# A change to a kernel

A Trainium2 kernel in Tile for eight cores. Each change is traced through the code before it is run; then its result is given, and at the end why.

## The inputs

From the reference program:

~~~python
kernel_name = 'mk_conv_preact_d2_conv_nchw64_d5a6e7'
~~~

The reference program's inputs, by name, type and shape, before any split over the cores:

~~~text
x: bfloat16 [8, 64, 256, 256]
L0_conv_w_LL: bfloat16 [64, 64]
L0_conv_b_LL: bfloat16 [64]
L0_conv_w_LH: bfloat16 [64, 64]
L0_conv_b_LH: bfloat16 [64]
L0_conv_w_HL: bfloat16 [64, 64]
L0_conv_b_HL: bfloat16 [64]
L0_conv_w_HH: bfloat16 [64, 64]
L0_conv_b_HH: bfloat16 [64]
L1_conv_weights1: bfloat16 [64, 64, 32, 32]
L1_conv_weights2: bfloat16 [64, 64, 32, 32]
~~~

## The kernel

This version passes the check below.

~~~python
import math
import ml_dtypes
import numpy as np
from concourse import bass, mybir
from concourse.libnrt import ArmIdentity
from concourse.kernels.custom_comms.operand import get_peer_info
_CORES = ("core_a", "core_b", "hbm")
_RANK_ARM = {a.logical: a for a in (ArmIdentity(k, n=128) for k in range(128))}
BF = mybir.dt.bfloat16
F32 = mybir.dt.float32
ALU = mybir.AluOpType
ACT = mybir.ActivationFunctionType
NB = 8
XR = 6
def input_shard_spec():
    return {
        "x": (None, None, _CORES, None),
        "L1_conv_weights1": (None, None, None, _CORES),
        "L1_conv_weights2": (None, None, None, _CORES),
    }
def _tables():
    n = np.arange(256)
    end = (n == 0) | (n == 255)
    eps_n = np.where(end, 1.0, 2.0)
    low = np.arange(32)
    kk = np.concatenate([low, 224 + low])
    eps_k = np.where((kk == 0) | (kk == 255), 1.0, 2.0)
    cos_l = np.cos(np.pi * n[:, None] * low[None, :] / 255.0)
    cos_k = np.cos(np.pi * n[:, None] * kk[None, :] / 255.0)
    dwf = eps_n[:, None] * cos_l
    dw = np.stack([dwf, dwf[n ^ 1]], 1).reshape(2, 128, 64).transpose(1, 0, 2)
    b01 = np.stack([dwf[0::2].sum(0), dwf[1::2].sum(0)])
    b3 = np.concatenate([-b01.sum(0, keepdims=True), b01]).reshape(3, 8, 4).transpose(0, 2, 1)
    b3 = np.repeat(b3[:, :, :, None], 16, 3).reshape(3, 512).astype(np.float32)
    dh = (eps_n[:, None] * cos_k).reshape(128, 2, 64)
    ck = (cos_k * eps_k[None, :]).T.reshape(2, 2, 16, 128, 2).transpose(1, 0, 2, 4, 3)
    cl = (cos_l * np.where(low == 0, 1.0, 2.0)[None, :]).T
    bf = ml_dtypes.bfloat16
    sgn = np.array([1.0, -1.0])
    mix = np.zeros((2, 64, 2, 2, 2, 64), np.float32)
    bc = np.zeros((4, 2, 3), np.float32)
    for s2 in range(2):
        for a in range(2):
            for eh in range(2):
                for ew in range(2):
                    mix[s2, :, a, eh, ew, :] = 0.25 * sgn[s2 * eh] * sgn[a * ew] * np.eye(64)
                    bc[2 * a + s2, eh, 1 + ew] = 0.5 * sgn[s2 * eh] * sgn[a * ew]
    w1 = np.zeros((128, 774), np.float32)
    w1[:, 0:512] = mix.reshape(128, 512)
    w1[:, 512:640] = np.eye(128)
    w1[:4, 640:646] = bc.reshape(4, 6)
    w2 = np.zeros((128, 640), np.float32)
    w1[:, 646:774] = dw.reshape(128, 128)
    w2[:, 0:128] = dh.reshape(128, 128)
    w2[:64, 128:384] = ck.reshape(64, 256)
    w2[:32, 384:640] = cl
    f = np.zeros((128, 132), np.float32)
    p = np.arange(128)
    f[:, 0:128] = ((p[:, None] % 64) // 2 == (p[None, :] % 64) // 2)
    for q in range(128):
        if q % 32 < 16:
            f[q, 128 + q % 2] = 1.0 / 32.0
            f[q, 130 + q % 2] = 1.0 / (32.0 * 4096.0)
    dc = np.zeros((8, 128, 1), np.float32)
    dc[0, :64, 0] = 510.0 * 510.0
    return w1.astype(bf), w2.astype(bf), f, dc, b3
def kernel(tc, ins, outs):
    nc = tc.nc
    out = outs[0]
    x = ins["x"]
    pid = nc.partition_id()
    t_w1, t_w2, t_f, t_dc, t_b3 = _tables()
    d_w1 = nc.inline_tensor(t_w1, name="tab_w1")
    d_w2 = nc.inline_tensor(t_w2, name="tab_w2")
    d_f = nc.inline_tensor(t_f, name="tab_f")
    d_b3 = nc.inline_tensor(t_b3, name="tab_b3")
    d_dc = nc.inline_tensor(t_dc, name="tab_dc")
    with (
        tc.tile_pool(name="cst", bufs=1) as cst,
        tc.tile_pool(name="wk", bufs=2) as wk,
        tc.tile_pool(name="one", bufs=1) as one,
        tc.tile_pool(name="pb", bufs=2, space=bass.MemoryType.PSUM) as pb,
        tc.tile_pool(name="ps", bufs=2, space=bass.MemoryType.PSUM) as ps,
    ):
        w1t = cst.tile([128, 774], BF, name="w1t")
        w2t = cst.tile([128, 640], BF, name="w2t")
        fc = cst.tile([128, 132], F32, name="fc")
        dcm = cst.tile([128, 1], F32, name="dcm")
        wl1 = cst.tile([128, 64, 128], BF, name="wl1")
        wm = cst.tile([128, 2, 128], F32, name="wm")
        wsum = cst.tile([128, 128], F32, name="wsum")
        bconst = cst.tile([128, 2], F32, name="bconst")
        wn = cst.tile([128, 2, 64], BF, name="wn")
        eps_t = cst.tile([128, 1], F32, name="eps_t")
        b4 = cst.tile([4, 64], BF, name="b4")
        csrc = cst.tile([1, 64], BF, name="csrc")
        cdst = cst.tile([8, NB, 64], BF, name="cdst")
        xb = [cst.tile([128, 16, 256], BF, name=f"xb{i}") for i in range(XR)]
        slots_d = cst.tile([128, 3, 4096], BF, name="slots_d")
        slots_x = [cst.tile([128, 4, 4096], BF, name=f"slots_x{i}") for i in range(2)]
        sg = [cst.tile([128, 2, 128], F32, name=f"sg{i}") for i in range(2)]
        yr = [cst.tile([128, 4, 2, 64], BF, name=f"yr{i}") for i in range(4)]
        b3 = cst.tile([3, 512], F32, name="b3")
        bc3 = cst.tile([3, 128], F32, name="bc3")
        mr3 = [cst.tile([128, 3], F32, name=f"mr3{i}") for i in range(2)]
        gall = [cst.tile([128, 16, 2, 64], BF, name=f"gall{i}") for i in range(3)]
        tz = [cst.tile([128, 64, 2, 2], BF, name=f"tz{i}") for i in range(2)]
        acc = [cst.tile([128, 2, 8], F32, name=f"acc{i}") for i in range(2)]
        mix = w1t[:, 0:512].rearrange("p (a e f) -> p a e f", a=2, e=2)
        idb = w1t[:, 512:640]
        bcf = w1t[0:4, 640:646].rearrange("p (h d) -> p h d", h=2)
        dw = w1t[:, 646:774].rearrange("p (c l) -> p c l", c=2)
        dh = w2t[:, 0:128].rearrange("p (d k) -> p d k", d=2)
        ck = w2t[0:64, 128:384].rearrange("p (d u) -> p d u", d=2)
        cl = w2t[:, 384:640]
        gm = fc[:, 0:128]
        wmode = wl1
        def load_x(b, n=1):
            t = xb[b % XR]
            s = 16 // n
            for j in range(n):
                for d in range(2):
                    nc.sync.dma_start(
                        out=t[64 * d : 64 * d + 64, s * j : s * j + s],
                        in_=x[b].rearrange("c (u d) w -> d c u w", d=2)[d][:, s * j : s * j + s],
                    )
        nc.gpsimd.memset(eps_t[:], 1e-5)
        warm = cst.tile([128, 1], F32, name="warm")
        nc.scalar.activation(out=warm[:], in_=eps_t[:], func=ACT.Sqrt)
        load_x(0, 2)
        for s, nm in enumerate("LL LH HL HH".split()):
            nc.gpsimd.dma_start(out=wn[64 * (s % 2) : 64 * (s % 2) + 64, s // 2], in_=ins["L0_conv_w_" + nm][:, :])
            nc.gpsimd.dma_start(out=b4[s : s + 1, :], in_=ins["L0_conv_b_" + nm][:].rearrange("(p o) -> p o", p=1))
        nc.gpsimd.dma_start(out=dcm[:], in_=d_dc[bass.ds(pid, 1), :, :].rearrange("r p o -> p (r o)"))
        nc.sync.dma_start(out=fc[:], in_=d_f[:, :])
        nc.sync.dma_start(out=w1t[:], in_=d_w1[:, :])
        nc.sync.dma_start(out=b3[:], in_=d_b3[:, :])
        load_x(1, 2)
        nc.sync.dma_start(out=w2t[:], in_=d_w2[:, :])
        def behind(ap):
            nc.sync.keepalive_nop([nc.sync.lower_ap(ap)])
        raw = [xb[XR - 2], xb[XR - 1]]
        prev = w2t[:]
        for o in range(2):
            for h, nm in enumerate(("L1_conv_weights1", "L1_conv_weights2")):
                behind(prev)
                prev = raw[o][64 * h : 64 * h + 64]
                nc.sync.dma_start(out=prev, in_=ins[nm][:, 32 * o : 32 * o + 32].rearrange("i o k l -> i o (k l)"))
        for b in range(2, XR - 2):
            for d in range(2):
                behind(prev)
                prev = xb[b][64 * d : 64 * d + 64]
                nc.sync.dma_start(out=prev, in_=x[b].rearrange("c (u d) w -> d c u w", d=2)[d])
        for i in range(2):
            nc.gpsimd.memset(tz[i][:], 0.0)
            nc.gpsimd.memset(acc[i][:], 0.0)
            nc.gpsimd.memset(mr3[i][:], 0.0)
        nc.gpsimd.memset(csrc[:], 0.0)
        for i in range(3):
            nc.vector.memset(gall[i][:], 0.0)
        recv = [t[:] for t in (slots_d, *slots_x, *sg, *yr, *gall, cdst)]
        with (
            tc.collective(replica_groups=[list(range(8))], shared_outs=recv, sems=10 * NB) as cc,
            tc.manual_schedule(engines={mybir.EngineType.PE, mybir.EngineType.DVE, mybir.EngineType.Activation, mybir.EngineType.Pool, mybir.EngineType.SP}),
        ):
            e1, e2, ey, e3, ec, ls, pd0, pd1, px0, px1 = (cc.sems[i * NB : (i + 1) * NB] for i in range(10))
            flight = []
            def stats_send(st, b, which, sem):
                pst = ps.tile([128, 512], F32, name="sm")
                nc.tensor.matmul(pst[0:2, 0:128], lhsT=st[:], rhs=gm, start=True, stop=True)
                so = wk.tile([2, 128], F32, name=f"so{which}")
                nc.vector.tensor_copy(out=so[:], in_=pst[0:2, 0:128])
                q = 32 * (b % 4)
                dst = sg[which][q : q + 16, b // 4, :]
                n = cc.remote_dma_broadcast_einops(dst, so[:], remote_sem=sem, repeat="R p f -> S (R p) f")
                cc.wait_inc(sem, n, acquire=[dst])
            def stats_recv(b, which):
                q = 32 * (b % 4)
                pst = ps.tile([128, 512], F32, name="sm")
                sel = fc[q : q + 16, 128 + 2 * which : 130 + 2 * which]
                nc.tensor.matmul(pst[:, 0:2], lhsT=sg[which][q : q + 16, b // 4, :], rhs=sel, start=True, stop=True)
                ms = wk.tile([128, 2], F32, name=f"ms{which}")
                nc.vector.tensor_copy(out=ms[:], in_=pst[:, 0:2])
                r = wk.tile([128, 1], F32, name=f"r{which}")
                nc.vector.scalar_tensor_tensor(out=r[:], in0=ms[:, 0:1], scalar=ms[:, 0:1], in1=ms[:, 1:2], op0=ALU.mult, op1=ALU.subtract)
                nc.vector.tensor_scalar(out=r[:], in0=r[:], scalar1=0.0, scalar2=None, op0=ALU.min)
                nc.scalar.activation(out=r[:], in_=r[:], func=ACT.Sqrt, bias=eps_t[:], scale=-1.0)
                nc.vector.reciprocal(out=r[:], in_=r[:])
                return ms, r
            def spectrum(b):
                t = xb[b % XR]
                sp = spec[b] = wk.tile([128, 2, 4, 8, 16], BF, name="spec", bufs=3)
                for uh in range(2):
                    xts = []
                    for wc in range(2):
                        xt = one.tile([128, 8, 128], BF, name="xt", bufs=4)
                        xts.append(xt)
                        pt = pb.tile([128, 8, 128], BF, name="pt")
                        for u in range(8):
                            nc.tensor.transpose(pt[:, u], t[:, 8 * uh + u, 128 * wc : 128 * wc + 128], idb)
                        if wc and b:
                            nc.vector.tensor_copy(out=xt[:], in_=pt[:])
                        else:
                            nc.scalar.copy(out=xt[:], in_=pt[:])
                        yield
                    pd_ = ps.tile([128, 512], F32, name="sm")
                    pv = pd_[:].rearrange("p (u f) -> p u f", u=8)
                    for u in range(8):
                        for wc in range(2):
                            nc.tensor.matmul(pv[:, u], lhsT=xts[wc][:, u, :], rhs=dw[:, wc], start=wc == 0, stop=wc == 1)
                    for i in range(2):
                        nc.scalar.copy(
                            out=sp[:, i, :, :, 8 * uh : 8 * uh + 8],
                            in_=pd_[:].rearrange("p (u t s j) -> p t j s u", u=8, t=2, s=8)[:, i])
                    yield
            def s1(b):
                t = xb[b % XR]
                st6 = wk.tile([128, 8, 6], F32, name="st6")
                for i in range(8):
                    nc.vector.bn_stats(out=st6[:, i, :], in_=t[:, 2 * i : 2 * i + 2, :].rearrange("p u w -> p (u w)"))
                    yield
                st = wk.tile([128, 2], F32, name="st1")
                nc.vector.bn_aggr(out=st[:], in_=st6[:].rearrange("p a b -> p (a b)"))
                nc.vector.scalar_tensor_tensor(out=st[:, 1:2], in0=st[:, 0:1], scalar=st[:, 0:1], in1=st[:, 1:2], op0=ALU.mult, op1=ALU.add)
                stats_send(st, b, 0, e1[b])
                yield
            def prep_weights():
                pst = ps.tile([128, 512], F32, name="sm")
                pw = pst[:, 0:256].rearrange("p (e h o) -> p e h o", e=2, h=2)
                for dy in range(2):
                    for eh in range(2):
                        for a in range(2):
                            nc.tensor.matmul(pw[64 * dy : 64 * dy + 64, :, eh ^ dy, :], lhsT=wn[:, a, :], rhs=mix[:, a, eh, :], start=a == 0, stop=a == 1)
                for h in range(2):
                    nc.tensor.matmul(pst[64 * h : 64 * h + 64, 256:258], lhsT=b4[:], rhs=bcf[:, h, 1:3], start=True, stop=True)
                    nc.tensor.matmul(pst[0:3, 384 + 64 * h : 448 + 64 * h], lhsT=bcf[:, h, :], rhs=b4[:], start=True, stop=True)
                nc.scalar.copy(out=wm[:].rearrange("p a b -> p (a b)"), in_=pst[:, 0:256])
                nc.scalar.copy(out=bconst[:], in_=pst[:, 256:258])
                nc.scalar.copy(out=bc3[:], in_=pst[0:3, 384:512])
                nc.gpsimd.tensor_tensor(out=wsum[:], in0=wm[:, 0], in1=wm[:, 1], op=ALU.add)
            def s2(b):
                t = xb[b % XR]
                ms, r = stats_recv(b, 0)
                yield
                a = wk.tile([128, 2, 128], BF, name="a")
                nc.vector.tensor_scalar(out=a[:], in0=wm[:], scalar1=r[:], scalar2=None, op0=ALU.mult)
                mr = mr3[b % 2]
                nc.vector.tensor_tensor(out=mr[:, 0:1], in0=ms[:, 0:1], in1=r[:], op=ALU.mult)
                pst = ps.tile([128, 512], F32, name="sm")
                nc.tensor.matmul(pst[:, 0:1], lhsT=wsum[:], rhs=mr[:, 0:1], start=True, stop=True)
                nc.tensor.matmul(pst[0:3, 128:256], lhsT=mr[:], rhs=wsum[:], start=True, stop=True)
                mwr = wk.tile([128, 1], F32, name="mwr")
                nc.vector.tensor_copy(out=mwr[:], in_=pst[:, 0:1])
                bias = wk.tile([128, 2], F32, name="bias")
                nc.vector.tensor_scalar(out=bias[:], in0=bconst[:], scalar1=mwr[:], scalar2=None, op0=ALU.subtract)
                row = wk.tile([3, 128], F32, name="row")
                nc.vector.tensor_tensor(out=row[:], in0=pst[0:3, 128:256], in1=bc3[:], op=ALU.add)
                ac = acc[b % 2]
                def group(g):
                    xv = t[:, 4 * g : 4 * g + 4, :].rearrange("p u (v d) -> p d u v", d=2)
                    bigs = [pb.tile([128, 512], F32, name="big", bufs=4) for _ in range(2)]
                    for dx in range(2):
                        for k in range(2):
                            nc.tensor.matmul(bigs[dx][:], lhsT=a[:, dx ^ k, :], rhs=xv[:, k], start=k == 0, stop=(k == 1 and dx == 0))
                        if dx:
                            nc.tensor.matmul(bigs[dx][:], lhsT=idb, rhs=xv[:, dx], start=False, stop=True)
                    for dx in range(2):
                        src = bigs[dx][:].rearrange("p (u v) -> p u v", u=4)
                        ao = ac[:, 0, 2 * g + dx : 2 * g + dx + 1]
                        if dx:
                            nc.scalar.activation(out=xv[:, dx], in_=src, func=ACT.Identity, bias=bias[:, dx : dx + 1], scale=1.0, accum_out=ao)
                        else:
                            nc.vector.scalar_tensor_tensor(out=xv[:, dx], in0=src, scalar=bias[:, dx : dx + 1], in1=xv[:, dx], op0=ALU.add, op1=ALU.add, accum_out=ao)
                def square(g):
                    junk = one.tile([128, 1024], BF, name="junk")
                    v = t[:, 4 * g : 4 * g + 4, :].rearrange("p u w -> p (u w)")
                    if b == 0 and g % 2:
                        nc.vector.scalar_tensor_tensor(out=junk[:], in0=v, scalar=1.0, in1=v, op0=ALU.mult, op1=ALU.mult, accum_out=ac[:, 1, g : g + 1])
                    else:
                        nc.scalar.activation(out=junk[:], in_=v, func=ACT.Square, accum_out=ac[:, 1, g : g + 1])
                yield
                group(0)
                yield
                group(1)
                square(0)
                yield
                sp = spec[b]
                py = ps.tile([128, 512], F32, name="sm")
                for j in range(4):
                    o = py[:, 128 * j : 128 * j + 128]
                    z0, z1 = (sp[:, i, j].rearrange("p s u -> p (s u)") for i in range(2))
                    nc.tensor.matmul(o, lhsT=z0, rhs=a[:, 0, :], start=True, stop=False)
                    nc.tensor.matmul(o, lhsT=z1, rhs=a[:, 1, :], start=False, stop=False)
                    nc.tensor.matmul(o, lhsT=z0, rhs=idb, start=False, stop=False)
                    nc.tensor.matmul(o, lhsT=b3[:, 128 * j : 128 * j + 128], rhs=row[:], start=False, stop=True)
                ys = wk.tile([128, 512], BF, name="ys")
                nc.vector.tensor_copy(out=ys[:], in_=py[:])
                n = cc.remote_dma_broadcast_einops(
                    yr[b % 4][:].rearrange("p j d o -> p (j d o)"), ys[:], remote_sem=ey[b],
                    rearrange="R (S u) f -> S (R u) f", sizes={"S": 8, "u": 16})
                cc.wait_inc(ey[b], n, acquire=[yr[b % 4][:]])
                square(1)
                yield
                group(2)
                yield
                group(3)
                square(2)
                yield
                square(3)
                st = wk.tile([128, 2], F32, name="st2")
                nc.vector.tensor_reduce(out=st[:], in_=ac[:], op=ALU.add, axis=mybir.AxisListType.X)
                stats_send(st, b, 1, e2[b])
                yield
            def s3(b):
                y = yr[b % 4]
                ms, r = stats_recv(b, 1)
                yield
                pst = ps.tile([128, 512], F32, name="sm")
                for l in range(4):
                    for h in range(2):
                        for d in range(2):
                            nc.tensor.matmul(
                                pst[64 * h : 64 * h + 64, 32 * l : 32 * l + 32],
                                lhsT=y[:, l, d, :], rhs=dh[:, d, 32 * h : 32 * h + 32],
                                start=d == 0, stop=d == 1)
                md = wk.tile([128, 1], F32, name="md")
                nc.vector.tensor_tensor(out=md[:], in0=ms[:, 0:1], in1=dcm[:], op=ALU.mult)
                z = tz[b % 2]
                zv = z[:].rearrange("p (k l) m h -> p k l m h", l=4)
                for h in range(2):
                    q = slice(64 * h, 64 * h + 64)
                    src = pst[q, 0:128].rearrange("p (l m k) -> p k l m", l=4, m=2)
                    nc.vector.tensor_scalar(out=zv[q, :, :, :, h], in0=src, scalar1=r[q], scalar2=None, op0=ALU.mult)
                nc.vector.tensor_scalar(out=z[0:64, 0, 0, 0:1], in0=pst[0:64, 0:1], scalar1=md[0:64], scalar2=r[0:64], op0=ALU.subtract, op1=ALU.mult)
                yield
                pf = ps.tile([128, 512], F32, name="sm")
                for m in range(64):
                    nc.tensor.matmul(pf[:, 4 * m : 4 * m + 4], lhsT=wmode[:, m, :], rhs=z[:, m].rearrange("p m h -> p (m h)"), start=True, stop=True)
                f = wk.tile([128, 4, 4, 16], BF, name="f")
                nc.vector.tensor_copy(out=f[:], in_=pf[:, 0:256].rearrange("p (k l j) -> p l j k", k=16, l=4))
                yield
                ptt = pb.tile([128, 8, 128], BF, name="pt")
                for l in range(4):
                    nc.tensor.transpose(ptt[0:64, l, :], f[:, l].rearrange("p j k -> p (j k)"), idb)
                ft = wk.tile([64, 4, 64], BF, name="ft")
                tv = ptt[:, 0:4, :].rearrange("p l (o m) -> p m l o", m=2)
                nc.vector.tensor_copy(out=ft[0:32], in_=tv[0:32, 0])
                nc.scalar.copy(out=ft[32:64], in_=tv[32:64, 1])
                yield
                pg = ps.tile([128, 512], F32, name="sm")
                gs = wk.tile([128, 2, 4, 64], BF, name="gs")
                for d in range(2):
                    nc.tensor.matmul(pg[:, 256 * d : 256 * d + 256], lhsT=ck[:, d, :], rhs=ft[:].rearrange("p l o -> p (l o)"), start=True, stop=True)
                nc.scalar.copy(out=gs[:, 0].rearrange("p l o -> p (l o)"), in_=pg[:, 0:256])
                nc.vector.tensor_copy(out=gs[:, 1].rearrange("p l o -> p (l o)"), in_=pg[:, 256:512])
                ga = gall[b % 3]
                if b:
                    nc.gpsimd.keepalive_nop([nc.gpsimd.lower_ap(gall[(b - 1) % 3][0:32])])
                if b >= 2:
                    nc.gpsimd.clobber_nop([nc.gpsimd.lower_ap(gall[(b + 1) % 3][0:32])])
                n = 0
                for d in range(2):
                    n += cc.remote_dma_broadcast_einops(
                        ga[0:32, :, d, :], gs[:, d], remote_sem=e3[b],
                        rearrange="R (S u) l o -> S (R l) u o", sizes={"S": 8, "u": 16})
                cc.wait_inc(e3[b], n, acquire=[ga[0:32]])
                yield
            def s4(b):
                t = xb[b % XR]
                ga = gall[b % 3]
                for g in range(4):
                    for h in range(2):
                        big = pb.tile([128, 2, 256], F32, name="big", bufs=4)
                        for i in range(2):
                            u = 4 * g + 2 * h + i
                            if h:
                                nc.tensor.matmul(big[:, i, :], lhsT=idb, rhs=t[:, u, :], start=True, stop=False)
                            nc.tensor.matmul(big[:, i, :], lhsT=ga[:, u].rearrange("p d o -> p (d o)"), rhs=cl, start=h == 0, stop=True)
                        dst = t[:, 4 * g + 2 * h : 4 * g + 2 * h + 2, :]
                        if h:
                            nc.scalar.copy(out=dst, in_=big[:])
                        else:
                            nc.vector.tensor_tensor(out=dst, in0=big[:], in1=dst, op=ALU.add)
                    yield
            def credit(b):
                nc.gpsimd.clobber_nop([nc.gpsimd.lower_ap(slots_d[:]), nc.gpsimd.lower_ap(slots_x[b % 2][:])])
                n = cc.remote_dma_broadcast_einops(cdst[:, b, :], csrc[:], remote_sem=ec[b], repeat="R p f -> S (R p) f")
                cc.wait_inc(ec[b], n, acquire=[cdst[:, b, :]])
                nc.gpsimd.clobber_nop([nc.gpsimd.lower_ap(cdst[:, b, :])])
            def write(b, src, r, u0, u1):
                us = 0.091 * (u1 - u0)
                for d in range(2):
                    ahead, k = 0.0, len(flight)
                    while k and ahead < 3.0:
                        k -= 1
                        ahead += flight[k][1]
                    if ahead >= 3.0 and k:
                        nc.sync.clobber_nop([nc.sync.lower_ap(flight[k - 1][0])])
                    dst = out[b].rearrange("o (r u d) w -> r d o u w", r=8, d=2)[r, d][:, u0:u1]
                    part = src[64 * d : 64 * d + 64]
                    flight.append((part, us))
                    nc.sync.dma_start(out=dst, in_=part, cond=pid == 0)
            def peer(base, r):
                return get_peer_info(_RANK_ARM[base + r].pa, _RANK_ARM[base].pa)
            def sent(b, r, base):
                cc.wait_inc(ls[b], 2 * peer(base, r).peer_dma_mask.bit_count(), acquire_for_writing=[xb[b % XR][:]], block_collective=True)
            def send(b, h):
                t = xb[b % XR]
                flat = t[:].rearrange("p u w -> p (u w)")
                sx = slots_x[b % 2]
                w = slice(2048 * h, 2048 * h + 2048)
                sd, px = (pd0, pd1)[h][b], (px0, px1)[h][b]
                for arm in tc.SwitchCoreId([mybir.EngineType.Pool], n=128):
                    r = arm.logical % 8
                    base = arm.logical - r
                    if r:
                        if h == 0 and b >= 2:
                            sent(b - 2, r, base)
                        p = peer(base, r)
                        dst, sem = (slots_d[:, r - 1, w], sd) if r < 4 else (sx[:, r - 4, w], px)
                        cc.remote_dma(dst, flat[:, w], remote_sem=sem, local_sem=ls[b], pid=p.peer_pid, routing_id=p.peer_routing_id, dma_engine_mask=p.peer_dma_mask)
                    else:
                        got = [sum(peer(base, q).peer_dma_mask.bit_count() for q in qs) for qs in (range(1, 4), range(4, 8))]
                        cc.wait_inc(sd, got[0], acquire=[slots_d[:, :, w]])
                        cc.wait_inc(px, got[1], acquire=[sx[:, :, w]])
            def writes(b):
                t = xb[b % XR]
                sx = slots_x[b % 2]
                def part(tile, i, h):
                    return tile[:, i, 2048 * h : 2048 * h + 2048].rearrange("p (u w) -> p u w", u=8)
                for h in range(2):
                    write(b, t[:, 8 * h : 8 * h + 8], 0, 8 * h, 8 * h + 8)
                for h in range(2):
                    for r in range(1, 4):
                        write(b, part(slots_d, r - 1, h), r, 8 * h, 8 * h + 8)
                    if b == 0:
                        for r in range(4, 8):
                            write(b, part(sx, r - 4, h), r, 8 * h, 8 * h + 8)
                if b:
                    for h in range(2):
                        for r in range(4, 8):
                            write(b, part(sx, r - 4, h), r, 8 * h, 8 * h + 8)
            spec = [None] * NB
            def spread():
                for o in range(2):
                    v = raw[o][:].rearrange("p u w -> p (u w)").rearrange("p (c q) -> p q c", q=64)
                    for i in range(8):
                        dst, src = wl1[:, 8 * i : 8 * i + 8, 64 * o : 64 * o + 64], v[:, 8 * i : 8 * i + 8]
                        if i % 2:
                            nc.scalar.copy(out=dst, in_=src)
                        else:
                            nc.gpsimd.tensor_copy(out=dst, in_=src)
                            yield
            def tail(b):
                if 2 <= b and b - 2 + XR < NB:
                    load_x(b - 2 + XR)
                writes(b)
            gens = {k: [f(b) for b in range(NB)] for k, f in (("bn", s1), ("sp", spectrum), ("s2", s2), ("s3", s3), ("s4", s4))}
            gens["sw"] = [spread()]
            def go(k, b, n=1):
                if b < len(gens[k]):
                    for _ in range(n):
                        next(gens[k][b], None)
            def slots(*rows):
                for row in rows:
                    for item in row:
                        if callable(item):
                            item()
                        else:
                            go(*item)
            go("bn", 0, 4)
            go("sp", 0, 2)
            go("bn", 0, 4)
            go("sp", 0, 3)
            go("bn", 0)
            prep_weights()
            go("sp", 0)
            slots(
                [("bn", 1), ("sp", 1)],
                [("bn", 1), ("sp", 1), ("sw", 0)],
                [("s2", 0), ("sw", 0)],
                [("s2", 0), ("sp", 1), ("sw", 0)],
                [("s2", 0), ("sw", 0)],
                [("s2", 0), ("bn", 1), ("sw", 0)],
                [("s2", 0), ("sp", 1)],
                [("s2", 0), ("bn", 1), ("sp", 1)],
                [("s2", 0), ("bn", 1), ("sw", 0)],
                [("s2", 0), ("bn", 1), ("sp", 1), ("sw", 0)],
                [("bn", 1, 3), ("sw", 0, 2)],
            )
            for b in range(XR - 2, XR):
                load_x(b)
            for b in range(NB):
                n = b + 1
                m = b + 2
                slots(
                    [("s2", n), ("sp", m), ("s3", b), ("bn", m)],
                    [("s3", b), ("s2", n), ("sp", m), ("bn", m)],
                    [("s3", b), ("s2", n), ("bn", m)],
                    [("s3", b), ("s2", n), ("sp", m), ("bn", m)],
                    [("s3", b), ("s2", n), ("bn", m)],
                    [("s2", n), ("sp", m), ("bn", m)],
                    [("s2", n), ("sp", m), ("bn", m)],
                    [("s4", b), ("bn", m, 2)],
                    [("s2", n), ("s4", b), (lambda: b and credit(b)), (lambda: send(b, 0)), ("sp", m)],
                    [("s4", b)],
                    [("s4", b), (lambda: send(b, 1)), (lambda: tail(b))],
                )
            for arm in tc.SwitchCoreId([mybir.EngineType.Pool], n=128):
                r = arm.logical % 8
                if r:
                    for b in range(NB - 2, NB):
                        sent(b, r, arm.logical - r)
~~~

## The check

Each version is built for the chip and then run in the instruction-level simulator with its race detector on. The run must end, and the outputs must be finite and agree with the reference within bounds. A version can fail by a data race, a semaphore race, a deadlock, NaN or inf, wrong values, a read of memory that it has not written, or a refusal by the build. The simulator fills memory that was never written with NaN and refuses most reads of bytes that still belong to an earlier tile. Tile gives a tile its slot at its first write; tiles of one tag take their slots in the order in which the code first writes them, while other ready work may be reordered; a deadlock over slots is found when the kernel is built.

## Change 1, to the kernel above

~~~diff
--- before.py
+++ after.py
@@ -29,51 +29,50 @@
     cos_k = np.cos(np.pi * n[:, None] * kk[None, :] / 255.0)
     dwf = eps_n[:, None] * cos_l
     dw = np.stack([dwf, dwf[n ^ 1]], 1).reshape(2, 128, 64).transpose(1, 0, 2)
-    b01 = np.stack([dwf[0::2].sum(0), dwf[1::2].sum(0)])
-    b3 = np.concatenate([-b01.sum(0, keepdims=True), b01]).reshape(3, 8, 4).transpose(0, 2, 1)
-    b3 = np.repeat(b3[:, :, :, None], 16, 3).reshape(3, 512).astype(np.float32)
     dh = (eps_n[:, None] * cos_k).reshape(128, 2, 64)
     ck = (cos_k * eps_k[None, :]).T.reshape(2, 2, 16, 128, 2).transpose(1, 0, 2, 4, 3)
     cl = (cos_l * np.where(low == 0, 1.0, 2.0)[None, :]).T
     bf = ml_dtypes.bfloat16
     sgn = np.array([1.0, -1.0])
     mix = np.zeros((2, 64, 2, 2, 2, 64), np.float32)
-    bc = np.zeros((4, 2, 3), np.float32)
+    bc = np.zeros((4, 2, 2), np.float32)
     for s2 in range(2):
         for a in range(2):
             for eh in range(2):
                 for ew in range(2):
                     mix[s2, :, a, eh, ew, :] = 0.25 * sgn[s2 * eh] * sgn[a * ew] * np.eye(64)
-                    bc[2 * a + s2, eh, 1 + ew] = 0.5 * sgn[s2 * eh] * sgn[a * ew]
+                    bc[2 * a + s2, eh, ew] = 0.5 * sgn[s2 * eh] * sgn[a * ew]
     w1 = np.zeros((128, 774), np.float32)
     w1[:, 0:512] = mix.reshape(128, 512)
     w1[:, 512:640] = np.eye(128)
-    w1[:4, 640:646] = bc.reshape(4, 6)
+    w1[:4, 640:644] = bc.reshape(4, 4)
     w2 = np.zeros((128, 640), np.float32)
     w1[:, 646:774] = dw.reshape(128, 128)
     w2[:, 0:128] = dh.reshape(128, 128)
     w2[:64, 128:384] = ck.reshape(64, 256)
     w2[:32, 384:640] = cl
-    f = np.zeros((128, 132), np.float32)
+    f = np.zeros((128, 260), np.float32)
     p = np.arange(128)
     f[:, 0:128] = ((p[:, None] % 64) // 2 == (p[None, :] % 64) // 2)
     for q in range(128):
         if q % 32 < 16:
             f[q, 128 + q % 2] = 1.0 / 32.0
             f[q, 130 + q % 2] = 1.0 / (32.0 * 4096.0)
-    dc = np.zeros((8, 128, 1), np.float32)
+    same = (p[:, None] % 64) == (p[None, :] % 64)
+    f[:, 132:260] = 255.0 * 255.0 * same * np.where((p[:, None] >= 64) & (p[None, :] >= 64), -1.0, 1.0)
+    dc = np.zeros((8, 128, 2), np.float32)
+    dc[0, :, 1] = 1.0
     dc[0, :64, 0] = 510.0 * 510.0
-    return w1.astype(bf), w2.astype(bf), f, dc, b3
+    return w1.astype(bf), w2.astype(bf), f, dc
 def kernel(tc, ins, outs):
     nc = tc.nc
     out = outs[0]
     x = ins["x"]
     pid = nc.partition_id()
-    t_w1, t_w2, t_f, t_dc, t_b3 = _tables()
+    t_w1, t_w2, t_f, t_dc = _tables()
     d_w1 = nc.inline_tensor(t_w1, name="tab_w1")
     d_w2 = nc.inline_tensor(t_w2, name="tab_w2")
     d_f = nc.inline_tensor(t_f, name="tab_f")
-    d_b3 = nc.inline_tensor(t_b3, name="tab_b3")
     d_dc = nc.inline_tensor(t_dc, name="tab_dc")
     with (
         tc.tile_pool(name="cst", bufs=1) as cst,
@@ -84,8 +83,8 @@
     ):
         w1t = cst.tile([128, 774], BF, name="w1t")
         w2t = cst.tile([128, 640], BF, name="w2t")
-        fc = cst.tile([128, 132], F32, name="fc")
-        dcm = cst.tile([128, 1], F32, name="dcm")
+        fc = cst.tile([128, 260], F32, name="fc")
+        dcm = cst.tile([128, 2], F32, name="dcm")
         wl1 = cst.tile([128, 64, 128], BF, name="wl1")
         wm = cst.tile([128, 2, 128], F32, name="wm")
         wsum = cst.tile([128, 128], F32, name="wsum")
@@ -100,15 +99,12 @@
         slots_x = [cst.tile([128, 4, 4096], BF, name=f"slots_x{i}") for i in range(2)]
         sg = [cst.tile([128, 2, 128], F32, name=f"sg{i}") for i in range(2)]
         yr = [cst.tile([128, 4, 2, 64], BF, name=f"yr{i}") for i in range(4)]
-        b3 = cst.tile([3, 512], F32, name="b3")
-        bc3 = cst.tile([3, 128], F32, name="bc3")
-        mr3 = [cst.tile([128, 3], F32, name=f"mr3{i}") for i in range(2)]
         gall = [cst.tile([128, 16, 2, 64], BF, name=f"gall{i}") for i in range(3)]
         tz = [cst.tile([128, 64, 2, 2], BF, name=f"tz{i}") for i in range(2)]
         acc = [cst.tile([128, 2, 8], F32, name=f"acc{i}") for i in range(2)]
         mix = w1t[:, 0:512].rearrange("p (a e f) -> p a e f", a=2, e=2)
         idb = w1t[:, 512:640]
-        bcf = w1t[0:4, 640:646].rearrange("p (h d) -> p h d", h=2)
+        bcf = w1t[0:4, 640:644].rearrange("p (h d) -> p h d", h=2)
         dw = w1t[:, 646:774].rearrange("p (c l) -> p c l", c=2)
         dh = w2t[:, 0:128].rearrange("p (d k) -> p d k", d=2)
         ck = w2t[0:64, 128:384].rearrange("p (d u) -> p d u", d=2)
@@ -134,7 +130,6 @@
         nc.gpsimd.dma_start(out=dcm[:], in_=d_dc[bass.ds(pid, 1), :, :].rearrange("r p o -> p (r o)"))
         nc.sync.dma_start(out=fc[:], in_=d_f[:, :])
         nc.sync.dma_start(out=w1t[:], in_=d_w1[:, :])
-        nc.sync.dma_start(out=b3[:], in_=d_b3[:, :])
         load_x(1, 2)
         nc.sync.dma_start(out=w2t[:], in_=d_w2[:, :])
         def behind(ap):
@@ -154,7 +149,6 @@
         for i in range(2):
             nc.gpsimd.memset(tz[i][:], 0.0)
             nc.gpsimd.memset(acc[i][:], 0.0)
-            nc.gpsimd.memset(mr3[i][:], 0.0)
         nc.gpsimd.memset(csrc[:], 0.0)
         for i in range(3):
             nc.vector.memset(gall[i][:], 0.0)
@@ -174,19 +168,28 @@
                 dst = sg[which][q : q + 16, b // 4, :]
                 n = cc.remote_dma_broadcast_einops(dst, so[:], remote_sem=sem, repeat="R p f -> S (R p) f")
                 cc.wait_inc(sem, n, acquire=[dst])
-            def stats_recv(b, which):
-                q = 32 * (b % 4)
+            def busy(dst, n):
+                for _ in range(n):
+                    nc.tensor.matmul(dst, lhsT=idb, rhs=w1t[:, 0:512], start=True, stop=True)
+            got = {}
+            def stats_recv(*what):
                 pst = ps.tile([128, 512], F32, name="sm")
-                sel = fc[q : q + 16, 128 + 2 * which : 130 + 2 * which]
-                nc.tensor.matmul(pst[:, 0:2], lhsT=sg[which][q : q + 16, b // 4, :], rhs=sel, start=True, stop=True)
-                ms = wk.tile([128, 2], F32, name=f"ms{which}")
-                nc.vector.tensor_copy(out=ms[:], in_=pst[:, 0:2])
-                r = wk.tile([128, 1], F32, name=f"r{which}")
-                nc.vector.scalar_tensor_tensor(out=r[:], in0=ms[:, 0:1], scalar=ms[:, 0:1], in1=ms[:, 1:2], op0=ALU.mult, op1=ALU.subtract)
-                nc.vector.tensor_scalar(out=r[:], in0=r[:], scalar1=0.0, scalar2=None, op0=ALU.min)
-                nc.scalar.activation(out=r[:], in_=r[:], func=ACT.Sqrt, bias=eps_t[:], scale=-1.0)
-                nc.vector.reciprocal(out=r[:], in_=r[:])
-                return ms, r
+                n = len(what)
+                ms = wk.tile([128, n, 2], F32, name=f"ms{n}", bufs=3)
+                r = wk.tile([128, n], F32, name=f"r{n}", bufs=3)
+                for i, (b, which) in enumerate(what):
+                    q = 32 * (b % 4)
+                    sel = fc[q : q + 16, 128 + 2 * which : 130 + 2 * which]
+                    nc.tensor.matmul(pst[:, 2 * i : 2 * i + 2], lhsT=sg[which][q : q + 16, b // 4, :], rhs=sel, start=True, stop=True)
+                    got[b, which] = (ms[:, i, 0:1], r[:, i : i + 1])
+                nc.vector.tensor_copy(out=ms[:].rearrange("p n s -> p (n s)"), in_=pst[:, 0 : 2 * n])
+                nc.vector.tensor_tensor(out=r[:], in0=ms[:, :, 0], in1=ms[:, :, 0], op=ALU.mult)
+                nc.vector.tensor_tensor(out=r[:], in0=r[:], in1=ms[:, :, 1], op=ALU.min)
+                nc.vector.tensor_tensor(out=r[:], in0=ms[:, :, 1], in1=r[:], op=ALU.subtract)
+                nc.scalar.activation(out=r[:], in_=r[:], func=ACT.Sqrt, bias=eps_t[:], scale=1.0)
+                def finish():
+                    nc.vector.reciprocal(out=r[:], in_=r[:])
+                return finish
             def spectrum(b):
                 t = xb[b % XR]
                 sp = spec[b] = wk.tile([128, 2, 4, 8, 16], BF, name="spec", bufs=3)
@@ -232,29 +235,24 @@
                         for a in range(2):
                             nc.tensor.matmul(pw[64 * dy : 64 * dy + 64, :, eh ^ dy, :], lhsT=wn[:, a, :], rhs=mix[:, a, eh, :], start=a == 0, stop=a == 1)
                 for h in range(2):
-                    nc.tensor.matmul(pst[64 * h : 64 * h + 64, 256:258], lhsT=b4[:], rhs=bcf[:, h, 1:3], start=True, stop=True)
-                    nc.tensor.matmul(pst[0:3, 384 + 64 * h : 448 + 64 * h], lhsT=bcf[:, h, :], rhs=b4[:], start=True, stop=True)
+                    nc.tensor.matmul(pst[64 * h : 64 * h + 64, 256:258], lhsT=b4[:], rhs=bcf[:, h, :], start=True, stop=True)
                 nc.scalar.copy(out=wm[:].rearrange("p a b -> p (a b)"), in_=pst[:, 0:256])
                 nc.scalar.copy(out=bconst[:], in_=pst[:, 256:258])
-                nc.scalar.copy(out=bc3[:], in_=pst[0:3, 384:512])
                 nc.gpsimd.tensor_tensor(out=wsum[:], in0=wm[:, 0], in1=wm[:, 1], op=ALU.add)
             def s2(b):
                 t = xb[b % XR]
-                ms, r = stats_recv(b, 0)
-                yield
+                mean, r = got[b, 0]
                 a = wk.tile([128, 2, 128], BF, name="a")
-                nc.vector.tensor_scalar(out=a[:], in0=wm[:], scalar1=r[:], scalar2=None, op0=ALU.mult)
-                mr = mr3[b % 2]
-                nc.vector.tensor_tensor(out=mr[:, 0:1], in0=ms[:, 0:1], in1=r[:], op=ALU.mult)
+                nc.vector.tensor_scalar(out=a[:], in0=wm[:], scalar1=r, scalar2=None, op0=ALU.mult)
+                mr = wk.tile([128, 1], F32, name="mr")
+                nc.vector.tensor_tensor(out=mr[:], in0=mean, in1=r, op=ALU.mult)
+                yield
                 pst = ps.tile([128, 512], F32, name="sm")
-                nc.tensor.matmul(pst[:, 0:1], lhsT=wsum[:], rhs=mr[:, 0:1], start=True, stop=True)
-                nc.tensor.matmul(pst[0:3, 128:256], lhsT=mr[:], rhs=wsum[:], start=True, stop=True)
+                nc.tensor.matmul(pst[:, 0:1], lhsT=wsum[:], rhs=mr[:], start=True, stop=True)
                 mwr = wk.tile([128, 1], F32, name="mwr")
                 nc.vector.tensor_copy(out=mwr[:], in_=pst[:, 0:1])
                 bias = wk.tile([128, 2], F32, name="bias")
                 nc.vector.tensor_scalar(out=bias[:], in0=bconst[:], scalar1=mwr[:], scalar2=None, op0=ALU.subtract)
-                row = wk.tile([3, 128], F32, name="row")
-                nc.vector.tensor_tensor(out=row[:], in0=pst[0:3, 128:256], in1=bc3[:], op=ALU.add)
                 ac = acc[b % 2]
                 def group(g):
                     xv = t[:, 4 * g : 4 * g + 4, :].rearrange("p u (v d) -> p d u v", d=2)
@@ -291,8 +289,7 @@
                     z0, z1 = (sp[:, i, j].rearrange("p s u -> p (s u)") for i in range(2))
                     nc.tensor.matmul(o, lhsT=z0, rhs=a[:, 0, :], start=True, stop=False)
                     nc.tensor.matmul(o, lhsT=z1, rhs=a[:, 1, :], start=False, stop=False)
-                    nc.tensor.matmul(o, lhsT=z0, rhs=idb, start=False, stop=False)
-                    nc.tensor.matmul(o, lhsT=b3[:, 128 * j : 128 * j + 128], rhs=row[:], start=False, stop=True)
+                    nc.tensor.matmul(o, lhsT=z0, rhs=idb, start=False, stop=True)
                 ys = wk.tile([128, 512], BF, name="ys")
                 nc.vector.tensor_copy(out=ys[:], in_=py[:])
                 n = cc.remote_dma_broadcast_einops(
@@ -302,6 +299,11 @@
                 square(1)
                 yield
                 group(2)
+                pst = ps.tile([128, 512], F32, name="sm")
+                for dx in range(2):
+                    nc.tensor.matmul(pst[:, 0:1], lhsT=fc[:, 132:260], rhs=bias[:, dx : dx + 1], start=dx == 0, stop=dx == 1)
+                corr[b] = wk.tile([128, 1], F32, name="corr", bufs=3)
+                nc.vector.tensor_scalar(out=corr[b][:], in0=pst[:, 0:1], scalar1=dcm[:, 1:2], scalar2=None, op0=ALU.mult)
                 yield
                 group(3)
                 square(2)
@@ -313,8 +315,7 @@
                 yield
             def s3(b):
                 y = yr[b % 4]
-                ms, r = stats_recv(b, 1)
-                yield
+                mean, r = got[b, 1]
                 pst = ps.tile([128, 512], F32, name="sm")
                 for l in range(4):
                     for h in range(2):
@@ -324,16 +325,19 @@
                                 lhsT=y[:, l, d, :], rhs=dh[:, d, 32 * h : 32 * h + 32],
                                 start=d == 0, stop=d == 1)
                 md = wk.tile([128, 1], F32, name="md")
-                nc.vector.tensor_tensor(out=md[:], in0=ms[:, 0:1], in1=dcm[:], op=ALU.mult)
+                nc.vector.scalar_tensor_tensor(out=md[:], in0=mean, scalar=dcm[:, 0:1], in1=corr[b][:], op0=ALU.mult, op1=ALU.subtract)
                 z = tz[b % 2]
                 zv = z[:].rearrange("p (k l) m h -> p k l m h", l=4)
                 for h in range(2):
                     q = slice(64 * h, 64 * h + 64)
                     src = pst[q, 0:128].rearrange("p (l m k) -> p k l m", l=4, m=2)
                     nc.vector.tensor_scalar(out=zv[q, :, :, :, h], in0=src, scalar1=r[q], scalar2=None, op0=ALU.mult)
-                nc.vector.tensor_scalar(out=z[0:64, 0, 0, 0:1], in0=pst[0:64, 0:1], scalar1=md[0:64], scalar2=r[0:64], op0=ALU.subtract, op1=ALU.mult)
+                for h, (m, mm, c) in enumerate(((0, 0, 0), (60, 1, 31))):
+                    q = slice(64 * h, 64 * h + 64)
+                    nc.vector.tensor_scalar(out=z[q, m, mm, h : h + 1], in0=pst[q, c : c + 1], scalar1=md[q], scalar2=r[q], op0=ALU.subtract, op1=ALU.mult)
                 yield
                 pf = ps.tile([128, 512], F32, name="sm")
+                busy(pf[:], 3)
                 for m in range(64):
                     nc.tensor.matmul(pf[:, 4 * m : 4 * m + 4], lhsT=wmode[:, m, :], rhs=z[:, m].rearrange("p m h -> p (m h)"), start=True, stop=True)
                 f = wk.tile([128, 4, 4, 16], BF, name="f")
@@ -348,6 +352,7 @@
                 nc.scalar.copy(out=ft[32:64], in_=tv[32:64, 1])
                 yield
                 pg = ps.tile([128, 512], F32, name="sm")
+                busy(pg[:], 2)
                 gs = wk.tile([128, 2, 4, 64], BF, name="gs")
                 for d in range(2):
                     nc.tensor.matmul(pg[:, 256 * d : 256 * d + 256], lhsT=ck[:, d, :], rhs=ft[:].rearrange("p l o -> p (l o)"), start=True, stop=True)
@@ -441,6 +446,7 @@
                         for r in range(4, 8):
                             write(b, part(sx, r - 4, h), r, 8 * h, 8 * h + 8)
             spec = [None] * NB
+            corr = [None] * NB
             def spread():
                 for o in range(2):
                     v = raw[o][:].rearrange("p u w -> p (u w)").rearrange("p (c q) -> p q c", q=64)
@@ -468,39 +474,39 @@
                             item()
                         else:
                             go(*item)
-            go("bn", 0, 4)
-            go("sp", 0, 2)
-            go("bn", 0, 4)
-            go("sp", 0, 3)
-            go("bn", 0)
+            fin = []
+            def get(*what):
+                def f():
+                    fin.append(stats_recv(*what))
+                return f
+            def done():
+                fin.pop()()
             prep_weights()
-            go("sp", 0)
             slots(
-                [("bn", 1), ("sp", 1)],
-                [("bn", 1), ("sp", 1), ("sw", 0)],
-                [("s2", 0), ("sw", 0)],
-                [("s2", 0), ("sp", 1), ("sw", 0)],
-                [("s2", 0), ("sw", 0)],
-                [("s2", 0), ("bn", 1), ("sw", 0)],
-                [("s2", 0), ("sp", 1)],
+                [("bn", 0, 4), ("sp", 0, 2), ("bn", 0, 5)],
+                [("sp", 0, 3), ("bn", 1, 2), get((0, 0)), done, ("s2", 0), ("sp", 0)],
+                [("sw", 0, 4), ("s2", 0), ("bn", 1)],
+                [("s2", 0), ("bn", 1)],
+                [("s2", 0), ("sw", 0), ("sp", 1)],
                 [("s2", 0), ("bn", 1), ("sp", 1)],
-                [("s2", 0), ("bn", 1), ("sw", 0)],
-                [("s2", 0), ("bn", 1), ("sp", 1), ("sw", 0)],
-                [("bn", 1, 3), ("sw", 0, 2)],
+                [("s2", 0), ("bn", 1), ("sp", 1)],
+                [("bn", 1, 2), ("sw", 0), ("sp", 1), ("bn", 1)],
+                [("s2", 0), ("sp", 1, 2), ("sw", 0, 3)],
             )
             for b in range(XR - 2, XR):
                 load_x(b)
             for b in range(NB):
                 n = b + 1
                 m = b + 2
+                both = get((b, 1), (n, 0)) if n < NB else get((b, 1))
                 slots(
-                    [("s2", n), ("sp", m), ("s3", b), ("bn", m)],
-                    [("s3", b), ("s2", n), ("sp", m), ("bn", m)],
-                    [("s3", b), ("s2", n), ("bn", m)],
-                    [("s3", b), ("s2", n), ("sp", m), ("bn", m)],
-                    [("s3", b), ("s2", n), ("bn", m)],
-                    [("s2", n), ("sp", m), ("bn", m)],
-                    [("s2", n), ("sp", m), ("bn", m)],
+                    [("sp", m), both, ("bn", m), done, ("s3", b), ("s2", n)],
+                    [("sp", m), ("bn", m), ("s2", n)],
+                    [("s3", b), ("bn", m), ("s2", n)],
+                    [("s3", b), ("sp", m), ("bn", m), ("s2", n)],
+                    [("s3", b), ("bn", m), ("s2", n)],
+                    [("sp", m), ("bn", m), ("s2", n)],
+                    [("sp", m), ("bn", m)],
                     [("s4", b), ("bn", m, 2)],
                     [("s2", n), ("s4", b), (lambda: b and credit(b)), (lambda: send(b, 0)), ("sp", m)],
                     [("s4", b)],
~~~

### Trace

1. Hunks in order.
 - `_tables`: drops `b3`; `bc` becomes (4,2,2); `f` widens 132→260 with a correction matrix; `dc` becomes (8,128,2).
 - Tiles: `fc` [128,260], `dcm` [128,2]; `b3`, `bc3`, `mr3` and their DMA and memsets go.
 - `stats_recv(*what)`: several statistics in one PSUM "sm" tile; tags `ms1/ms2`, `r1/r2`, bufs 3; dictionary `got`; returns `finish`. New `busy`.
 - `prep_weights`: one bias matmul per `h` instead of two.
 - `s2`: receive removed from the generator; its `yield` removed; a new `yield` after `mr`; `row` and the `b3` matmul removed.
 - `s2` after `group(2)`: new `pst`, `corr[b]` (bufs 3).
 - `s3`: receive and its `yield` removed; `md` uses `corr`; two DC patches; `busy` on `pf` and `pg`.
 - Schedule: prologue and main-loop slots rewritten with `get`, `done`, `both`.

2. Tables and slices. `w1t[0:4, 640:644]` is filled by `w1[:4, 640:644] = bc.reshape(4, 4)`, and `rearrange("p (h d) -> p h d", h=2)` gives [4,2,2]. `bcf[:, h, :]` is two columns, matching `pst[..., 256:258]`. `fc[:, 132:260]` is 128 columns, loaded whole by `nc.sync.dma_start(out=fc[:], in_=d_f[:, :])`. `dcm` gets (r p o) = 8·128·2 rows, 2 per partition for one `pid`. All new constants have writers.

3. Does the outer `got` clash with `send`? There `got = [sum(...)...]` is assigned inside `send`, so it is that function's local. `corr` is assigned before any generator first runs. Neither name is unbound.

4. `stats_recv` operands. `ms` is [128,n,2], `pst[:, 0 : 2 * n]` flattens to the same 2n. `min(mean², Ex²)` subtracted from Ex² gives a non-negative variance, then Sqrt with eps, then `finish` takes the reciprocal. Every DVE `tensor_tensor` here has SBUF inputs; the only PSUM read is the single-input copy. PSUM is not given two DVE inputs, so the Trainium skill's warning on that (PSUM page) is not met. Does anybody read `r` before `done`? Both `s3` and `s2` items stand after `done` in their row; closed.

5. `busy(pf[:], 3)`: each matmul writes 512 fp32 columns, one bank, `start=True, stop=True`, and the next 64 write 4 columns each with `start=True`. The later matmuls overwrite columns 0..255, and only `pf[:, 0:256]` is read. As the PSUM page of the Trainium skill has it, a start matmul clears written bits and overwrites, so the junk cannot be added in. For `pg` both halves are rewritten. Harmless.

6. `s3` patches. `z[q, m, mm, h : h + 1]` for h=1: m=60 means k=15, l=0 (k·4+l), mm=1. Source column is l·32+m·16+k = 16+15 = 31, matching `c` = 31. `zv[..., h]` writes the same element first and DVE rewrites it. `md[q]` and `r[q]` cover the same 64 partitions as `z[q]`. Indices agree.

7. Generator lengths against the schedule. `s1`: eight `bn_stats` yields plus one after `stats_send` = 9. Prologue b=0: 4+5 = 9. b=1: 2+1+1+1+1+2+1 = 9. Loop: rows 1 to 7 give 7, row 8 gives 2, total 9. `spectrum`: (2+1)·2 = 6; b=0: 2+3+1 = 6; b=1: 1+1+1+1+2 = 6; loop rows 1, 2, 4, 6, 7, 9 = 6. `spread`: 8 yields and a tail copy, 9 calls; 4+1+1+3 = 9. `s3`: z, pf/f, ft, pg/send = 4; loop rows 1, 3, 4, 5 = 4. All four match.

8. `s2` now. Segments in order: (1) `a`, `mr`, new `yield`; (2) `pst`, `mwr`, `bias`, then the unchanged `yield` in front of `group(0)`; (3) `group(0)`; (4) `group(1)`, `square(0)`; (5) `py`, `ys`, broadcast, `square(1)`; (6) `group(2)`, `corr`; (7) `group(3)`, `square(2)`; (8) `square(3)`, `st`, `stats_send(st, b, 1, e2[b])`. That is 8.
 Is the `yield` before `group(0)` perhaps gone? The hunk `@@ -232,29 +235,24 @@` ends at the `xv =` line with an offset of -2, and the next hunk begins `-291 ... +289`, also -2. No line between them changed, so it remains.
 Calls, prologue b=0: rows 2, 3, 4, 5, 6, 7 and 9 = 7. Loop for n: rows 1, 2, 3, 4, 5, 6 and 9 = 7; row 7 is `[("sp", m), ("bn", m)]`, and rows 8, 10 and 11 hold no `s2`. The old rows gave 8 calls in both places. One call is short.

9. Does a later call finish it? The loop asks only for `("s2", n)` with n = b+1; for n=1 the generator of 0 is left behind. After the loop only `sent` runs. So segment 8 runs for no b: `square(3)`, the reduction and the second `stats_send` are never issued, and nothing increments `e2`.

10. Who then reads `sg[1]`? Loop b=0: `both = get((b, 1), (n, 0))` runs `stats_recv((0, 1), (1, 0))`, whose first matmul has `lhsT=sg[which][q : q + 16, b // 4, :]` = `sg[1][0:16, 0, :]`. The only writer of `sg[1]` is the broadcast inside `stats_send` with which=1, and `cc.wait_inc(sem, n, acquire=[dst])` sits in that same call. There is no memset of `sg`. The wait disappears together with the send, so nothing blocks: no deadlock, and no racing writer either. The matmul reads bytes nobody wrote.

11. Consequence. `sg` is in `recv`, passed as `shared_outs`, just like `slots_d`, which also has no local memset; so placement does not depend on the missing send as far as the printed lines go. The simulator's unwritten bytes are NaN. The matmul yields NaN in `pst[:, 0:2]`, then in `ms[:, 0]`, `r` and `md`, then in `z`, the modes, `gs`, `ga` and `out`. It hits every b, on all cores and every schedule.

12. Remaining places. `get((1,0))` reads `sg[0][32:48]`, sent in prologue row 8 by the ninth `bn` call; fine. `corr[0]` is made in segment 6, which does run, before `s3(0)`. `sp[0]` is complete before segment 5 in row 6. The `wk` tags added are tiny; no space concern.

13. Weighing. One fault is certain: the second statistics are never sent and `sg[1]` is read unwritten at the first main-loop row. It is reached before any output, with no wait to hang on. The cause is an unwritten read; by the stated NaN fill it shows as NaN on the way, so the forecast is E, with G as the close alternative if the read itself is refused.

Verdict before the run: it produces NaN or inf (chance of passing: 3 in 100).

### Result

The version read memory that it had not written, or went out of bounds.

~~~text
concourse.bass_interp.WorkerFailure: Worker process crashed during simulation: 1 (exit code 1), 2 (exit code 1), 3 (exit code 1), 4 (exit code 1), 5 (exit code 1), 6 (exit code 1), 7 (exit code 1), 8 (exit code 1)
Worker 1 raised RuntimeError: Attempt to read data for sbuf tensor sg1_139 (id: 29) accessed memory that's uninitialized
(The other workers' errors are in this exception's `raised`, and on stderr.)
~~~

## Trying a fix

Steps 8 to 10 found this: `sg1_139` in Worker 1's message is `sg[1]`, unwritten because `s2` has eight segments for seven calls. The added `yield` after `mr` caused it; removing it fits both the prologue and the loop without altering either schedule.

~~~diff
--- before.py
+++ after.py
@@ -247,5 +247,4 @@
                 mr = wk.tile([128, 1], F32, name="mr")
                 nc.vector.tensor_tensor(out=mr[:], in0=mean, in1=r, op=ALU.mult)
-                yield
                 pst = ps.tile([128, 512], F32, name="sm")
                 nc.tensor.matmul(pst[:, 0:1], lhsT=wsum[:], rhs=mr[:], start=True, stop=True)
~~~

Seven segments now meet seven calls, so the last one issues `stats_send(st, b, 1, e2[b])` before the next `both`. The `py` segment moves one call earlier, to row 5 of the prologue and row 4 of the loop; `spec[b]` is complete by then. Each `sm` tile still lives within one call, so its two slots suffice. The DC and k=255 corrections also agree on recount. A hidden race or value error remains the smaller risk. Chance of passing: 89 in 100.

The patched version failed with a data race.

~~~text
concourse.bass_interp.WorkerRaceCondition: Worker process crashed during simulation: 1 (exit code 1), 5 (exit code 1), 6 (exit code 1), 7 (exit code 1), 8 (exit code 1)
Worker 1 raised bass_rust.PsumBankConflict: PSUM bank conflict (core 0): PE WRITE(sm_545) and the earlier PE WRITE(sm_545) both use PSUM bank 6, partitions 0-31, and nothing orders them: the earlier instruction is PE instruction #364 and engine PE is only synchronized with PE instructions through #315. PSUM collision: two Tensor Engine matmuls from different row tiles (stationary operands at SBUF partitions 0 and 32, tiling mode 32x128) write the same PSUM bank quadrant (partitions 0-127 and 0-127) without ordering. The PE array runs different row tiles of one tiling mode concurrently; on trn2 [cut]
[cut]
~~~

### A second try, on top of the first

The first fault is gone: `sg[1]` is now written, and the run reaches a collision it hid. On core 0 two PE writes to `sm_545` share bank 6, partitions 0-31; the earlier is #364, while PE is synchronized only through #315. Their stationary operands start at partitions 0 and 32. That matches `get((b, 1), (n, 0))` at b = 0: in `stats_recv`, q is 0 and then 32, each `lhsT` has 16 partitions, and the change puts both results in one `pst`. Queue order does not protect different row tiles of one tiling mode that write one bank and quadrant; the Trainium skill's PSUM page says their simultaneous access collides. Each pair has b and b + 1, so q always differs. The repair gives each matmul its own `sm` tile, with its copy, and keeps the joined arithmetic. No other printed PSUM tile mixes row tiles.

~~~diff
--- before.py
+++ after.py
@@ -174,14 +174,14 @@
             got = {}
             def stats_recv(*what):
-                pst = ps.tile([128, 512], F32, name="sm")
                 n = len(what)
                 ms = wk.tile([128, n, 2], F32, name=f"ms{n}", bufs=3)
                 r = wk.tile([128, n], F32, name=f"r{n}", bufs=3)
                 for i, (b, which) in enumerate(what):
+                    pst = ps.tile([128, 512], F32, name="sm")
                     q = 32 * (b % 4)
                     sel = fc[q : q + 16, 128 + 2 * which : 130 + 2 * which]
-                    nc.tensor.matmul(pst[:, 2 * i : 2 * i + 2], lhsT=sg[which][q : q + 16, b // 4, :], rhs=sel, start=True, stop=True)
+                    nc.tensor.matmul(pst[:, 0:2], lhsT=sg[which][q : q + 16, b // 4, :], rhs=sel, start=True, stop=True)
+                    nc.vector.tensor_copy(out=ms[:, i], in_=pst[:, 0:2])
                     got[b, which] = (ms[:, i, 0:1], r[:, i : i + 1])
-                nc.vector.tensor_copy(out=ms[:].rearrange("p n s -> p (n s)"), in_=pst[:, 0 : 2 * n])
                 nc.vector.tensor_tensor(out=r[:], in0=ms[:, :, 0], in1=ms[:, :, 0], op=ALU.mult)
                 nc.vector.tensor_tensor(out=r[:], in0=r[:], in1=ms[:, :, 1], op=ALU.min)
~~~

Two live `sm` tiles occupy separate banks, so the two row tiles no longer write one bank. A slot's reuse waits for its DVE copy, which orders the PE writes. Both slots suffice: each copy follows its own matmul, and no `sm` tile stays open across calls. PSUM remains at eight banks, and `ms[:, i]` receives the same two values. A further hidden race or a bound on the values could still fail the run. Chance of passing: 88 in 100.

The patched version passed the check.

The run bears out both repairs together: seven segments for seven calls, and one `sm` tile for each received statistic. It does not test either alone, and the patched version was not run on a chip. The faults are cured, not hidden. Given up are the added pause after `mr`, the shared `pst` and the single joined copy; a joined receive now takes both `sm` slots in turn. The code shows no other place to mend.

## Why change 1 failed

A generator runs only as far as its calls carry it. Before the change 8 calls met 8 segments in the prologue and in the loop, so `stats_send(st, b, 1, e2[b])` was reached. Its `cc.wait_inc` only announces a count, for which this core's later accesses to the acquired buffer wait. With the send unissued that wait is gone too, so the read is refused instead of hanging. The deciding rule is the stated check's on unwritten memory.

The second fault is one of PSUM. The run's collision report gives that rule. Before the change each `stats_recv` call took its own `sm` tile, and two live tiles never share a bank; a slot's reuse waited for the copy that read it.

A chip would be harmed too (not run): the code never delivers those statistics, so `r` and `md` come from whatever SBUF holds.

The trace in hindsight. The cause of the first failure was right, but the stated outcome was not: step 13 says "it shows as NaN on the way", whereas the simulator refused the read itself and no NaN was reported. Step 13 did keep that refusal as its alternative.

Steps 8 to 10 decided it. The recounts of steps 6 and 7 hold (9, 6, 9 and 4 calls; column 31).

The trace missed the second fault. Step 4 tests the DVE operands of `stats_recv` but not where the two stationary operands start, and step 12 passes over it. The first failure hid it until the first try.

Step 2 is false in "(r p o) = 8·128·2 rows": the slice `bass.ds(pid, 1)` is 1·128·2.

The result agrees with step 10's "no deadlock": there was no hang. Step 11's path to `out` was not reached. Placement in step 11 rests on code not printed.

To carry over. When a change alters the `yield`s of a generator or the hand-written schedule that calls it, recount the segments against the calls in every row, for the prologue and the loop separately, and see whether the last segment holds a send that later code reads. When a change joins matmuls in one PSUM tile, compare the start partitions of their stationary operands.
